# Final layer norm of the second batch's selected rows: scale and shift moved to GpSimd, last tile finished on VectorE, end-of-kernel store wait moved to the sync engine

A Trainium2 kernel in raw Bass, reviewed for correctness before it was run.

## The reference

~~~python
import numpy as np
import jax
import jax.numpy as jnp
def _softmax(x, axis=-1):
    return jax.nn.softmax(x, axis=axis)
def _gelu(x):
    return jax.nn.gelu(x, approximate=True)
def _silu(x):
    return jax.nn.silu(x)
def _sigmoid(x):
    return jax.nn.sigmoid(x)
def _layernorm(x, axis=-1, eps=1e-05):
    m = jnp.mean(x, axis=axis, keepdims=True)
    v = jnp.var(x, axis=axis, keepdims=True)
    return (x - m) / jnp.sqrt(v + eps)
def _scatter_add(tgt, idx, src, axis=0):
    return tgt.at[idx].add(src)
def _segment_sum(src, seg, n):
    return jax.ops.segment_sum(src, seg, n)
kernel_name = 'mk_seq_postln_d2_jaxref_r4_7ae0bc'
def setup_inputs(seed: int=0):
    np.random.seed(seed)
    _w = jnp.asarray
    def _L0_attn_setup():
        import jax, jax.numpy as jnp
        import numpy as np
        B, T, C, H = (4, 1024, 512, 16)
        Dh = C // H
        def _feature_map(x):
            return jax.nn.elu(x) + 1.0
        key = jax.random.key(seed)
        ks = jax.random.split(key, 7)
        s = 0.02
        return {'x': jax.random.normal(ks[0], (B, T, C), dtype=jnp.float32), 'cos': jax.random.uniform(ks[1], (T, Dh), dtype=jnp.float32), 'sin': jax.random.uniform(ks[2], (T, Dh), dtype=jnp.float32), 'Wq': jax.random.normal(ks[3], (C, C), dtype=jnp.float32) * s, 'Wk': jax.random.normal(ks[4], (C, C), dtype=jnp.float32) * s, 'Wv': jax.random.normal(ks[5], (C, C), dtype=jnp.float32) * s, 'Wo': jax.random.normal(ks[6], (C, C), dtype=jnp.float32) * s}
    _L0_attn_in = _L0_attn_setup()
    def _L0_ffn_setup():
        import jax, jax.numpy as jnp
        import numpy as np
        _FP4_LUT = jnp.array([0.0, 0.5, 1.0, 1.5, 2.0, 3.0, 4.0, 6.0, -0.0, -0.5, -1.0, -1.5, -2.0, -3.0, -4.0, -6.0], dtype=jnp.float32)
        GROUP_SIZE = 128
        EPS = 1e-06
        def _dequant_fp4(packed_i32, scales_f16, group_size):
            out_f, in_p = packed_i32.shape
            w = packed_i32.astype(jnp.uint32)
            shifts = jnp.arange(8, dtype=jnp.uint32) * 4
            nib = w[:, :, None] >> shifts & jnp.uint32(15)
            vals = _FP4_LUT[nib.astype(jnp.int32)].reshape(out_f, in_p * 8)
            s = scales_f16.astype(jnp.float32).T
            s_full = jnp.repeat(s, group_size, axis=1)
            return vals * s_full
        key = jax.random.key(seed)
        k1, k2, k3, k4, k5 = jax.random.split(key, 5)
        B, S, H, I = (4, 512, 512, 1408)
        x = jax.random.normal(k1, (B, S, H), dtype=jnp.float32)
        gate_up_packed = jax.random.randint(k2, (2 * I, H // 8), 0, 2147483647, dtype=jnp.int32)
        gate_up_scales = jax.random.uniform(k3, (H // GROUP_SIZE, 2 * I), dtype=jnp.float32).astype(jnp.float16)
        down_packed = jax.random.randint(k4, (H, I // 8), 0, 2147483647, dtype=jnp.int32)
        down_scales = jax.random.uniform(k5, (I // GROUP_SIZE, H), dtype=jnp.float32).astype(jnp.float16)
        return {'x': x, 'gate_up_packed': gate_up_packed, 'gate_up_scales': gate_up_scales, 'down_packed': down_packed, 'down_scales': down_scales}
    _L0_ffn_in = _L0_ffn_setup()
    def _L1_attn_setup():
        import jax, jax.numpy as jnp
        import numpy as np
        from jax import lax
        B, L, H = (2, 1024, 512)
        NH = 16
        DK = H // NH
        C = 64
        EPS = 1e-05
        N_LAYER = 24
        def _gla_chunk(q, k, v, gf):
            b, Ls, dk = q.shape
            dv = v.shape[-1]
            n = Ls // C
            qc = q.reshape(b, n, C, dk).transpose(1, 0, 2, 3)
            kc = k.reshape(b, n, C, dk).transpose(1, 0, 2, 3)
            vc = v.reshape(b, n, C, dv).transpose(1, 0, 2, 3)
            gc = gf.reshape(b, n, C, dk).transpose(1, 0, 2, 3)
            Bc = jnp.cumsum(gc, axis=2)
            tril = jnp.tril(jnp.ones((C, C), bool))
            def step(S, inp):
                qh, kh, vh, Bh = inp
                Blast = Bh[:, -1, :]
                D = Bh[:, :, None, :] - Bh[:, None, :, :]
                A = jnp.einsum('bid,bjd,bijd->bij', qh, kh, jnp.exp(D))
                A = jnp.where(tril, A, 0.0)
                o_intra = jnp.einsum('bij,bjv->biv', A, vh)
                o_inter = jnp.einsum('bid,bdv->biv', qh * jnp.exp(Bh), S)
                kd = kh * jnp.exp(Blast[:, None, :] - Bh)
                S_new = S * jnp.exp(Blast)[..., None] + jnp.einsum('bjd,bjv->bdv', kd, vh)
                return (S_new, o_intra + o_inter)
            S0 = jnp.zeros((b, dk, dv), q.dtype)
            _, o = lax.scan(step, S0, (qc, kc, vc, Bc))
            return o.transpose(1, 0, 2, 3).reshape(b, Ls, dv)
        key = jax.random.key(seed)
        ks = jax.random.split(key, 7)
        std = 0.02
        return {'hidden_states': jax.random.normal(ks[0], (B, L, H), jnp.float32), 'Wq': jax.random.normal(ks[1], (DK, H), jnp.float32) * std, 'Wk': jax.random.normal(ks[2], (DK, H), jnp.float32) * std, 'Wog': jax.random.normal(ks[3], (H, H), jnp.float32) * std, 'Wig': jax.random.normal(ks[4], (H, H), jnp.float32) * std, 'Wo': jax.random.normal(ks[5], (H, H), jnp.float32) * (std / np.sqrt(2 * N_LAYER)), 'g_norm_w': jnp.ones((H,), jnp.float32)}
    _L1_attn_in = _L1_attn_setup()
    def _L1_ffn_setup():
        import jax, jax.numpy as jnp
        import numpy as np
        B, S, D, DFF = (4, 1024, 512, 2048)
        CAPACITY_FACTOR = 0.5
        K = int(CAPACITY_FACTOR * S)
        key = jax.random.key(seed)
        ks = jax.random.split(key, 5)
        hidden_states = jax.random.normal(ks[0], (B, S, D), dtype=jnp.float32)
        router_weight = jax.random.normal(ks[1], (D,), dtype=jnp.float32) * 0.02
        router_bias = jnp.zeros((1,), dtype=jnp.float32)
        w1 = jax.random.normal(ks[2], (D, DFF), dtype=jnp.float32) * (1.0 / np.sqrt(D))
        b1 = jnp.zeros((DFF,), dtype=jnp.float32)
        w2 = jax.random.normal(ks[3], (DFF, D), dtype=jnp.float32) * (1.0 / np.sqrt(DFF))
        b2 = jnp.zeros((D,), dtype=jnp.float32)
        return {'hidden_states': hidden_states, 'router_weight': router_weight, 'router_bias': router_bias, 'w1': w1, 'b1': b1, 'w2': w2, 'b2': b2}
    _L1_ffn_in = _L1_ffn_setup()
    _d = {'L0_attn_x': _L0_attn_in['x'], 'L0_attn_cos': _L0_attn_in['cos'], 'L0_attn_sin': _L0_attn_in['sin'], 'L0_attn_Wq': _L0_attn_in['Wq'], 'L0_attn_Wk': _L0_attn_in['Wk'], 'L0_attn_Wv': _L0_attn_in['Wv'], 'L0_attn_Wo': _L0_attn_in['Wo'], 'L0_ffn_gate_up_packed': _L0_ffn_in['gate_up_packed'], 'L0_ffn_gate_up_scales': _L0_ffn_in['gate_up_scales'], 'L0_ffn_down_packed': _L0_ffn_in['down_packed'], 'L0_ffn_down_scales': _L0_ffn_in['down_scales'], 'L1_attn_Wq': _L1_attn_in['Wq'], 'L1_attn_Wk': _L1_attn_in['Wk'], 'L1_attn_Wog': _L1_attn_in['Wog'], 'L1_attn_Wig': _L1_attn_in['Wig'], 'L1_attn_Wo': _L1_attn_in['Wo'], 'L1_attn_g_norm_w': _L1_attn_in['g_norm_w'], 'L1_ffn_router_weight': _L1_ffn_in['router_weight'], 'L1_ffn_router_bias': _L1_ffn_in['router_bias'], 'L1_ffn_w1': _L1_ffn_in['w1'], 'L1_ffn_b1': _L1_ffn_in['b1'], 'L1_ffn_w2': _L1_ffn_in['w2'], 'L1_ffn_b2': _L1_ffn_in['b2']}
    _x0 = _d['L0_attn_x']
    _d['L0_attn_x'] = jax.random.normal(jax.random.fold_in(jax.random.key(seed), 1), (2, 1024, 512), dtype=_x0.dtype)
    del _x0
    return _d
def reference(L0_attn_x, L0_attn_cos, L0_attn_sin, L0_attn_Wq, L0_attn_Wk, L0_attn_Wv, L0_attn_Wo, L0_ffn_gate_up_packed, L0_ffn_gate_up_scales, L0_ffn_down_packed, L0_ffn_down_scales, L1_attn_Wq, L1_attn_Wk, L1_attn_Wog, L1_attn_Wig, L1_attn_Wo, L1_attn_g_norm_w, L1_ffn_router_weight, L1_ffn_router_bias, L1_ffn_w1, L1_ffn_b1, L1_ffn_w2, L1_ffn_b2):
    def _L0_attn_ref(x, cos, sin, Wq, Wk, Wv, Wo):
        import jax, jax.numpy as jnp
        import numpy as np
        B, T, C, H = (4, 1024, 512, 16)
        Dh = C // H
        def _feature_map(x):
            return jax.nn.elu(x) + 1.0
        b, t, c = x.shape
        h, dh = (H, c // H)
        def proj(W):
            y = jnp.einsum('btc,oc->bto', x, W)
            return y.reshape(b, t, h, dh).transpose(0, 2, 1, 3)
        q = _feature_map(proj(Wq))
        k = _feature_map(proj(Wk))
        v = proj(Wv)
        kv = jnp.einsum('bhtd,bhte->bhde', k, v)
        z = 1.0 / (jnp.einsum('bhtd,bhd->bht', q, k.sum(axis=2)) + 1e-06)
        out = jnp.einsum('bhtd,bhde,bht->bhte', q, kv, z)
        out = out.transpose(0, 2, 1, 3).reshape(b, t, c)
        return jnp.einsum('btc,oc->bto', out, Wo)
    def _L0_ffn_ref(x, gate_up_packed, gate_up_scales, down_packed, down_scales):
        import jax, jax.numpy as jnp
        import numpy as np
        _FP4_LUT = jnp.array([0.0, 0.5, 1.0, 1.5, 2.0, 3.0, 4.0, 6.0, -0.0, -0.5, -1.0, -1.5, -2.0, -3.0, -4.0, -6.0], dtype=jnp.float32)
        GROUP_SIZE = 128
        EPS = 1e-06
        def _dequant_fp4(packed_i32, scales_f16, group_size):
            out_f, in_p = packed_i32.shape
            w = packed_i32.astype(jnp.uint32)
            shifts = jnp.arange(8, dtype=jnp.uint32) * 4
            nib = w[:, :, None] >> shifts & jnp.uint32(15)
            vals = _FP4_LUT[nib.astype(jnp.int32)].reshape(out_f, in_p * 8)
            s = scales_f16.astype(jnp.float32).T
            s_full = jnp.repeat(s, group_size, axis=1)
            return vals * s_full
        I = gate_up_packed.shape[0] // 2
        w_gu = _dequant_fp4(gate_up_packed, gate_up_scales, GROUP_SIZE)
        w_down = _dequant_fp4(down_packed, down_scales, GROUP_SIZE)
        gate_up = jnp.einsum('bsh,oh->bso', x, w_gu)
        gate, up = (gate_up[..., :I], gate_up[..., I:])
        h = jax.nn.silu(gate) * up
        y = jnp.einsum('bsi,hi->bsh', h, w_down)
        rms = jnp.sqrt(jnp.mean(y * y, axis=-1, keepdims=True) + EPS)
        return y / rms
    def _L1_attn_ref(hidden_states, Wq, Wk, Wog, Wig, Wo, g_norm_w):
        import jax, jax.numpy as jnp
        import numpy as np
        from jax import lax
        B, L, H = (2, 1024, 512)
        NH = 16
        DK = H // NH
        C = 64
        EPS = 1e-05
        N_LAYER = 24
        def _gla_chunk(q, k, v, gf):
            b, Ls, dk = q.shape
            dv = v.shape[-1]
            n = Ls // C
            qc = q.reshape(b, n, C, dk).transpose(1, 0, 2, 3)
            kc = k.reshape(b, n, C, dk).transpose(1, 0, 2, 3)
            vc = v.reshape(b, n, C, dv).transpose(1, 0, 2, 3)
            gc = gf.reshape(b, n, C, dk).transpose(1, 0, 2, 3)
            Bc = jnp.cumsum(gc, axis=2)
            tril = jnp.tril(jnp.ones((C, C), bool))
            def step(S, inp):
                qh, kh, vh, Bh = inp
                Blast = Bh[:, -1, :]
                D = Bh[:, :, None, :] - Bh[:, None, :, :]
                A = jnp.einsum('bid,bjd,bijd->bij', qh, kh, jnp.exp(D))
                A = jnp.where(tril, A, 0.0)
                o_intra = jnp.einsum('bij,bjv->biv', A, vh)
                o_inter = jnp.einsum('bid,bdv->biv', qh * jnp.exp(Bh), S)
                kd = kh * jnp.exp(Blast[:, None, :] - Bh)
                S_new = S * jnp.exp(Blast)[..., None] + jnp.einsum('bjd,bjv->bdv', kd, vh)
                return (S_new, o_intra + o_inter)
            S0 = jnp.zeros((b, dk, dv), q.dtype)
            _, o = lax.scan(step, S0, (qc, kc, vc, Bc))
            return o.transpose(1, 0, 2, 3).reshape(b, Ls, dv)
        x = hidden_states
        q = jax.nn.softmax(x @ Wq.T, axis=-1)
        k = jax.nn.sigmoid(x @ Wk.T)
        v = x
        gf = jax.nn.log_sigmoid(-k)
        o = _gla_chunk(q, k, v, gf)
        go = o @ Wog.T + x @ Wig.T
        on = o * lax.rsqrt(jnp.mean(o * o, axis=-1, keepdims=True) + EPS) * g_norm_w
        o = on * (go * jax.nn.sigmoid(go))
        return o @ Wo.T
    def _L1_ffn_ref(hidden_states, router_weight, router_bias, w1, b1, w2, b2):
        import jax, jax.numpy as jnp
        import numpy as np
        B, S, D, DFF = (4, 1024, 512, 2048)
        CAPACITY_FACTOR = 0.5
        K = int(CAPACITY_FACTOR * S)
        b, s, d = hidden_states.shape
        scores = jnp.einsum('bsd,d->bs', hidden_states, router_weight) + router_bias[0]
        top_scores, indices = jax.lax.top_k(scores, K)
        weights = jax.nn.sigmoid(top_scores)
        selected = jnp.take_along_axis(hidden_states, indices[:, :, None], axis=1)
        h = jax.nn.gelu(jnp.einsum('bkd,df->bkf', selected, w1) + b1)
        processed = jnp.einsum('bkf,fd->bkd', h, w2) + b2
        weighted = processed * weights[:, :, None]
        flat = hidden_states.reshape(b * s, d)
        flat_idx = (indices + jnp.arange(b)[:, None] * s).reshape(-1)
        out = flat.at[flat_idx].add(weighted.reshape(b * K, d))
        return out.reshape(b, s, d)
    x = L0_attn_x
    x = _layernorm(x + _L0_attn_ref(x, L0_attn_cos, L0_attn_sin, L0_attn_Wq, L0_attn_Wk, L0_attn_Wv, L0_attn_Wo), axis=-1)
    x = _layernorm(x + _L0_ffn_ref(x, L0_ffn_gate_up_packed, L0_ffn_gate_up_scales, L0_ffn_down_packed, L0_ffn_down_scales), axis=-1)
    x = _layernorm(x + _L1_attn_ref(x, L1_attn_Wq, L1_attn_Wk, L1_attn_Wog, L1_attn_Wig, L1_attn_Wo, L1_attn_g_norm_w), axis=-1)
    x = _layernorm(x + _L1_ffn_ref(x, L1_ffn_router_weight, L1_ffn_router_bias, L1_ffn_w1, L1_ffn_b1, L1_ffn_w2, L1_ffn_b2), axis=-1)
    return x
_drawn_inputs = setup_inputs
def setup_inputs(seed=0):
    import zlib
    import numpy as np
    out = dict(_drawn_inputs(seed))
    spreads = {'L1_attn_g_norm_w': (1.0, 0.6), 'L1_ffn_b1': (0.0, 0.542), 'L1_ffn_b2': (0.0, 0.365)}
    factors = {'L0_attn_Wq': 8.0,
     'L0_attn_Wk': 8.0,
     'L0_attn_Wv': 6.115,
     'L0_attn_Wo': 6.081,
     'L1_attn_Wq': 8.0,
     'L1_attn_Wk': 8.0,
     'L1_attn_Wog': 4.808,
     'L1_attn_Wig': 2.831}
    for name, (base, spread) in spreads.items():
        noise = np.random.default_rng([zlib.crc32(name.encode()), seed]).standard_normal(out[name].shape)
        drawn = base * np.exp(spread * noise) if base else spread * noise
        out[name] = jnp.asarray(drawn.astype(out[name].dtype))
    for name, factor in factors.items():
        out[name] = (out[name] * factor).astype(out[name].dtype)
    return out
~~~

## The kernel before

This version passed the check below.

Parts that the change does not touch are left out, as marked.

~~~python
from contextlib import ExitStack
import concourse.bass as bass
from concourse import mybir
F32 = mybir.dt.float32
F32R = mybir.dt.float32r
F16 = mybir.dt.float16
I32 = mybir.dt.int32
U16 = mybir.dt.uint16
ALU = mybir.AluOpType
ACT = mybir.ActivationFunctionType
AX = mybir.AxisListType
ds = bass.ds
P = 128
NB = 2
T = 1024
C = 512
KC = C // P
BLK = 512
TB = BLK // P
NBLK = NB * T // BLK
HEADS = 16
DH = C // HEADS
HG = P // DH
LN_EPS = 1e-5
I_FF = 1408
IT = I_FF // P
NIB = 8
DN_SLOTS = 8
SIGN_AND_MAGNITUDE = -0x72000000
# ... lines 30 to 34 left out
def layer_norm_block(dve, n, r, st, mv, var, rstd, filler, s_r, s_st, s_ag, s_var, s_rstd, s_out):
# ... lines 36 to 42 left out
    dve.wait_ge(s_ag, TB * n + TB)
    dve.tensor_scalar(var[:, :], mv[:, :, 1], LN_EPS, None, ALU.add).then_inc(s_var, 1)
    dve.wait_ge(s_rstd, n + 1)
    for t in range(TB):
# ... lines 47 to 53 left out
class Constants:
    def __init__(self, nc, ctx):
        def sb(name, shape, dt=F32):
            return ctx.enter_context(nc.sbuf_tensor(name, shape, dt))
# ... lines 58 to 63 left out
        self.to_half = sb("to_half", [P, P])
        self.minus_half = sb("minus_half", [P, TB])
        self.steps = ctx.enter_context(nc.semaphore("const_steps"))
        self.ready = ctx.enter_context(nc.semaphore("const_ready"))
    def make(self, pool):
# ... lines 69 to 74 left out
        h = P // 2
        pool.memset(self.minus_half[:, :], -0.5)
        pool.memset(self.ones[:, :], 1.0)
        pool.memset(self.to_half[:, :], 0.0)
# ... lines 79 to 88 left out
        done(pool.tensor_copy(self.to_half[0:h, 0:h], self.before[0:h, 0:h]))
        done(pool.tensor_scalar(self.to_half[h:P, h:P], self.upto[h:P, h:P], -1.0, None, ALU.mult))
        v = self.head_mask[:, :].rearrange("p (h e) -> p h e", e=DH)
        done(pool.affine_select(out=v, in_=v, compare_op=ALU.is_ge, fill=0.0, base=0,
# ... lines 93 to 95 left out
class Carried:
    def __init__(self, nc, ctx):
# ... lines 98 to 100 left out
        ctx.enter_context(nc.sbuf_tensor("arena", [P, size // 4], F32))
        self.ps = ctx.enter_context(nc.psum_tensor("ps", [P, 8, 512], F32))
# ... lines 103 to 109 left out
        self.gu_scale = ctx.enter_context(nc.sbuf_tensor("gu_scale", [P, 2 * IT, KC], F32))
        self.shift = ctx.enter_context(nc.sbuf_tensor("shift", [P, 1], I32))
        self.late_st = ctx.enter_context(nc.sbuf_tensor("late_st", [P, 6], F32))
        self.late_mv = ctx.enter_context(nc.sbuf_tensor("late_mv", [P, 2], F32))
        self.late_var = ctx.enter_context(nc.sbuf_tensor("late_var", [P, 1], F32))
        self.late_rstd = ctx.enter_context(nc.sbuf_tensor("late_rstd", [P, 1], F32))
        self.last_mv = ctx.enter_context(nc.sbuf_tensor("last_mv", [P, 2], F32))
        self.last_rstd = ctx.enter_context(nc.sbuf_tensor("last_rstd", [P, 1], F32))
    def put(self, name, shape, at, dt=F32):
        return self.nc.alloc_sbuf_tensor_at(name, shape, dt, offset=self.at + int(at * 1024))
def linear_attention(nc, x_in, xT, wT, gu_packed, gu_scales, dn_packed, dn_scales, dn_parts, carried, const):
    ctx, sems = ExitStack(), []
    ctx.callback(clear_semaphores, nc, sems)
    with ctx:
        def sb(name, shape, dt=F32):
            return ctx.enter_context(nc.sbuf_tensor(name, shape, dt))
        def sem(name):
            sems.append(nc.alloc_semaphore(name))
# ... lines 128 to 131 left out
        WK, WV, WQ, WO = range(4)
        NT = T // P
# ... lines 134 to 137 left out
        SEL = 4
        PAD = 3 * SEL
# ... lines 140 to 155 left out
        SLOTS_A = 6
        SLOTS_B, LATE_CHUNK = 6, 16
# ... lines 158 to 171 left out
        KV, SMALL, PROJ, GROUP, ROWS_T = 0, 1, 4, 4, 0
        Q_BANK = (2, 3, 2, 3)
        Y_BANK = ((0, 2, 3, 1, 0, 2, 3, 1), (2, 0, 3, 1, 2, 0, 3, 1))
# ... lines 175 to 240 left out
        WARM, WARM_MORE = 9, 4
        NGU = 2 * IT
        NCHUNK = NGU + DN_SLOTS
        def nib_slot(n):
            return n % SLOTS_A if n < LATE_CHUNK else 4 + (n - LATE_CHUNK) % SLOTS_B
        def use_of_slot(n):
            held = [m for m in range(n) if nib_slot(m) == nib_slot(n)]
            return sum(KC if m < NGU else 1 for m in held + [n]), held[-1] if held else None
        @block.sync
        def _(sp):
            def packed(n):
                i = nib_slot(n)
                held = use_of_slot(n)[1]
                if held is not None:
                    sp.wait_ge(s_v, held + 1)
                elif n >= LATE_CHUNK:
# ... lines 257 to 312 left out
        def _(act):
# ... lines 314 to 322 left out
            def values(n):
# ... lines 324 to 326 left out
                out = gu_val[:, n, :, :].rearrange("p k o -> p (k o)") if n < NGU else dn_val[:, n - NGU, :]
                act.activation(out, nib[nib_slot(n)][:, :].bitcast(F16)[:, 1:2 * C:2], ACT.Copy, scale=FP16_UNBIAS).then_inc(s_v, 1)
            def key_exp(b, n):
                i = NT * b + n
# ... lines 331 to 340 left out
            def query_exp(b, h, m):
# ... lines 342 to 344 left out
                act.wait_ge(s_k, NT * (b + 1))
                act.activation(e[:, :], ps[:, Q_BANK[m], :], ACT.Relu, scale=-1.0).then_inc(s_er, 1)
                act.wait_ge(s_er, i + 1)
                act.activation(e[:, :], e[:, :], ACT.Exp, scale=-1.0).then_inc(s_eq, 1)
            def kv_high(b):
                act.wait_ge(s_kvtp, b + 1)
# ... lines 351 to 359 left out
            def normalise(b, t):
                i = NT * b + t
                r = x[2 * b + t // TB][:, t % TB, :]
                act.wait_ge(s_shf, i + 1)
                act.activation(r, r, ACT.Identity, bias=off[i % 2][:, :], scale=rstd[t % 2][:, :]).then_inc(s_out, 1)
            def rows_high(c):
                act.wait_ge(s_ft, c + 1)
# ... lines 367 to 433 left out
        def _(dve):
# ... lines 435 to 448 left out
            def nibbles(n):
# ... lines 450 to 452 left out
                dve.wait_ge(s_n1, n + 1)
                dve.tensor_scalar(nib[i][:, :], nib[i][:, :], SIGN_AND_MAGNITUDE, None, ALU.bitwise_and).then_inc(s_n2, 1)
            def keys(b, n):
                i = NT * b + n
                dve.wait_ge(s_ek, i + 1)
                done(dve.tensor_scalar(e[:, :], e[:, :], 1.0, None, ALU.min))
                dve.wait_ge(s_kvt, max(0, i - 1))
                if b:
# ... lines 461 to 488 left out
            def inverse(b, h):
                dve.wait_ge(s_z, 2 * b + h + 1)
                dve.wait_ge(s_bc, 2 * b + h)
                done(dve.tensor_scalar(inv[b][:, :], ps[:, SMALL, 0:P], 1e-6, None, ALU.add))
                dve.reciprocal(inv[b][:, :], inv[b][:, :]).then_inc(s_zi, 1)
            def normalised(b, h, g):
                dve.wait_ge(s_bc, 2 * b + h + 1)
# ... lines 496 to 509 left out
            def statistics(b, t):
# ... lines 511 to 517 left out
                dve.wait_ge(s_rstd, max(0, i - 1))
                dve.tensor_scalar(var[t % 2][:, :], mv[mv_of(b, t)][:, 1:2], LN_EPS, None, ALU.add).then_inc(s_var, 1)
            def finish(b, t):
                residual(b, t)
# ... lines 522 to 542 left out
            for b in range(NB):
                for n in range(NT):
# ... lines 545 to 550 left out
                    if b == 0:
# ... lines 552 to 557 left out
                        elif n == 6:
                            dve.wait_ge(s_ds, 16)
                            dve.tensor_scalar(dn_scale_hi[:, :].bitcast(U16), dn_scale16[:, :].bitcast(U16), 0xFFFE, None,
                                              ALU.bitwise_and).then_inc(s_dsp, 1)
                            dve.wait_ge(s_dsp, 1)
# ... lines 563 to 616 left out
        def _(pool):
# ... lines 618 to 628 left out
            for i in range(NB * NT - 1):
# ... lines 630 to 633 left out
                b, t = divmod(i, NT)
                scale = rstd[rstd_of(b, t)]
                pool.wait_ge(s_out, max(0, i - 1))
                pool.tensor_tensor(scale[:, :], var[i % 2][:, :], const.minus_half[:, 0:1], ALU.pow).then_inc(s_rstd, 1)
                if i < NB * NT - 2:
                    pool.wait_ge(s_rstd, i + 1)
                    pool.tensor_scalar(off[i % 2][:, :], mv[t % 3][:, 0:1], scale[:, :], -1.0, ALU.mult, ALU.mult).then_inc(s_shf, 1)
        @block.tensor
        def _(pe):
# ... lines 643 to 804 left out
RMS_EPS = 1e-6
class FinishRows:
# ... lines 807 to 839 left out
    def inverse_rms(self, pool, b):
        pool.wait_ge(self.s_ms, b + 1)
        pool.tensor_tensor(self.rms[:, :], self.ms[:, :], self.const.minus_half[:, :], ALU.pow).then_inc(self.s_rms, 1)
    def residual(self, dve, b, t):
        if t == 0:
# ... lines 845 to 854 left out
    def variance(self, dve, b):
# ... lines 856 to 859 left out
        dve.wait_ge(self.s_ag, TB * b + TB)
        dve.tensor_scalar(self.var[:, :], self.mv[:, :, 1], LN_EPS, None, ALU.add).then_inc(self.s_var, 1)
    def inverse_std(self, pool, b):
        pool.wait_ge(self.s_var, b + 1)
        pool.tensor_tensor(self.rstd[:, :], self.var[:, :], self.const.minus_half[:, :], ALU.pow).then_inc(self.s_rstd, 1)
    def step(self, dve, b, i):
        if i < 2 * TB:
# ... lines 867 to 877 left out
HALF = 64
DK = 32
DOWN = 2
GLA_EPS = 1e-5
D_FF = 2048
FT = D_FF // P
TOP = T // 2
NT8 = T // P
def feed_forward_to_end(nc, carried, dn_packed, dn_parts, wqkT, wogT, wigT, woT, norm_w, router_w, router_b, x3, score,
# ... lines 887 to 889 left out
    with ctx:
        def sb(name, shape, dt=F32):
            return ctx.enter_context(nc.sbuf_tensor(name, shape, dt))
        def sem(name):
            sems.append(nc.alloc_semaphore(name))
            return sems[-1]
        WQK, WIG, WOG, WO = range(4)
        NW = 4
        REP = P // DK
# ... lines 899 to 902 left out
        HS = 3
# ... lines 904 to 911 left out
        SCALES = 4
# ... lines 913 to 962 left out
        NCH = len(chunks)
        SLOTS = 3
# ... lines 965 to 968 left out
        m_raw = [put(f"mw_raw{i}", [P, 2, C], at_) for i, at_ in enumerate((8, 12, 72))]
        scores = [put("scores0", [P, T], 152), put("scores1", [P, T], 104)]
        junk = put("junk", [P, T], 156)
        diag = [put(f"diag{b}", [P, NT8, P], 16 * b) for b in range(NB)]
        xsel = [put(f"xsel{b}", [P, TB, C], 16 * b) for b in range(NB)]
        mxt_hi = put("mxt_hi", [P, KC, BLK], 132, F32R)
        mxt_lo = put("mxt_lo", [P, KC, BLK], 140, F32R)
        h_hi = [put(f"mh_hi{i}", [P, BLK], at_, F32R) for i, at_ in enumerate((188, 190, 102))]
        h_lo = [put(f"mh_lo{i}", [P, BLK], 194 + 2 * i, F32R) for i in range(HS)]
        h = [put(f"mh{i}", [P, BLK], at_) for i, at_ in enumerate((200, 84))]
        b2_sb = put("b2_sb", [P, C], 148)
        b1_sb = sb("b1_sb", [P, FT])
        pair = sb("pair", [P, NB * NT8, 2])
        counts = sb("counts", [P, 3, NT8])
        row = [sb(f"row{b}", [P, NT8], I32) for b in range(NB)]
        sel = [sb(f"sel{b}", [P, TB, 2]) for b in range(NB)]
        m_st = put("mst", [P, TB, 6], 150)
        m_mv = put("mmv", [P, TB, 2], 150 + 1 / 8)
        m_var = put("mvar", [P, TB], 150 + 2 / 8)
        m_rstd = put("mrstd", [P, TB], 150 + 3 / 8)
        m_neg = put("mneg", [P, TB], 151 + 4 / 8)
        m_shift = put("mshift", [P, TB], 151 + 5 / 8)
        m_root = put("mroot", [P, TB], 151 + 6 / 8)
        p_st = put("p_st", [P, 2, 6], 150 + 4 / 8)
        p_mv = [put(f"p_mv{i}", [P, 2, 2], 150 + (5 + i) / 8) for i in range(2)]
        p_var = [put(f"p_var{i}", [P, 2], 150 + (7 + i) / 8) for i in range(2)]
        p_rstd = [put(f"p_rstd{i}", [P, 2], 150 + (9 + i) / 8) for i in range(2)]
        m_filler = sb("mfiller", [P, 1])
        ps = carried.ps
        TOK, Y, F, AS, BC, OT = 3, 4, 5, 6, 6, 7
        D_COL = 128
        MY, H = 0, 4
        FY, FG = 0, 4
        LATE_Y = 1
        s_nw = sem("norm_w_loaded")
        s_w = [sem(f"gw_loaded{i}") for i in range(NW)]
        s_fold = sem("norm_w_folded")
        s_wh = sem("gw_hi_done")
        s_wl = sem("gw_lo_done")
        s_zero = sem("q_pair_zeroed")
        s_tp = sem("bx_transposed")
# ... lines 1010 to 1098 left out
        s_px = [sem(f"plain_loaded{i}") for i in range(SLOTS)]
        s_pout = sem("plain_rows_ready")
        s_all = [sem(f"plain_rows_stored{i}") for i in range(SLOTS)]
        m_tp = sem("mx_transposed")
        m_xth = sem("mxt_hi_done")
        m_xtl = sem("mxt_lo_done")
        m_h1 = sem("mh_projected")
        m_g = sem("gelu_done")
        m_hh = sem("mh_hi_done")
        m_hl = sem("mh_lo_done")
        m_y = sem("my_added")
        m_yt = sem("my_tile_whole")
        m_b2 = sem("b2_weighted")
        m_r = sem("mresidual_added")
        s_mst = sem("mstats_done")
        m_ag = sem("maggregated")
        m_vr = sem("mvar_ready")
        m_rs = sem("mrstd_ready")
        m_out = sem("mx_out_ready")
        m_rt = sem("mroot_ready")
        m_ng = sem("mnegated_mean_ready")
        m_sf = sem("mshift_ready")
        m_oa = sem("mx_out_ready_by_act")
        s_scat = sem("pairs_scattered")
        s_pr0 = sem("batch_0_pairs_loaded")
        s_pr = sem("batch_1_pairs_loaded")
        s_sel = sem("selected_gathered")
        s_fin = sem("selected_stored")
        rows = FinishRows(nc, x, y_sb, f_junk, const, sb, sem)
        block = ctx.enter_context(nc.Block())
        LAST = NBLK - 1
        T_AT = (8, 1, 1)
        FRONT_X, FRONT_QK, FRONT_TOK, FRONT_SUMS = 0, 1, 2, 4
        TAKE, SQUARES_LAST, ROWS, ROWS_LAST = 2, 5, 4, 6
        def transposes_at(b, j):
            if b < LAST:
                return b + 1 if j == T_AT[b] else None
            return NBLK if j == FRONT_X else None
        def unit(b, j, part):
            return 2 * (IT * b + j) + part
        def qk_bank(n):
# ... lines 1140 to 1162 left out
        NPL = NB * NT8 // 2
        NPB = NPL // NB
# ... lines 1165 to 1231 left out
            sp.wait_ge(s_y, TB * NBLK)
            sp.dma_start(b2_sb[:, :], b2.to_broadcast([P, C])).then_inc(m_b2l, 16)
            store(LAST)
            for n in range(7, NCH):
                chunk(n)
            for n in range(NBLK):
                sp.wait_ge(s_sto[n], 16 * TB)
            for k in range(NPL + 1):
                if k < NPL:
                    if k < SLOTS:
                        for n in range(NCH - SLOTS, NCH):
                            if n % SLOTS == k:
                                lower_done(sp, n)
                    else:
                        sp.wait_ge(s_all[k % SLOTS], 16 * (k // SLOTS))
                    sp.dma_start(m_raw[k % SLOTS][:, :, :], x3[2 * k:2 * k + 2, :, :].rearrange("t p c -> p t c")).then_inc(s_px[k % SLOTS], 16)
                if k >= 1:
                    sp.wait_ge(s_pout, 2 * k)
                    sp.dma_start(out[2 * k - 2:2 * k, :, :].rearrange("t p c -> p t c"), m_raw[(k - 1) % SLOTS][:, :, :]).then_inc(s_all[(k - 1) % SLOTS], 16)
            plain_stored(sp, NPL)
        @block.scalar
        def _(act):
            def weight_high(i):
                act.wait_ge(s_w[i], 32 if i == WQK else 16)
                act.activation(w_hi[i][:, :, :], w_raw[i][:, :, :], ACT.Copy).then_inc(s_wh, 1)
            def x_high(k, c):
                act.wait_ge(s_tp, KC * (k - 1) + c + 1)
                act.activation(xt_hi[k % 2][:, c, :], ps[:, x_bank(k, c), :], ACT.Copy).then_inc(s_xth, 1)
            def down_values(j):
                act.wait_ge(s_n2, j - DN_SLOTS + 1)
                act.wait_ge(s_dh, j - DN_SLOTS + 1)
                act.wait_ge(s_dl, j - DN_SLOTS + 1)
                act.activation(dn_val[:, j - DN_SLOTS, :], nib[j - DN_SLOTS][:, :].bitcast(F16)[:, 1:2 * C:2], ACT.Copy,
                               scale=FP16_UNBIAS).then_inc(s_dv, 1)
            def first_group(b, j, part):
                u = unit(b, j, part)
                act.wait_ge(s_gu, KC * u + 1)
                if part == 0:
                    act.wait_ge(s_fsg, max(0, u // 2 - 1))
                else:
                    act.wait_ge(s_h, max(0, u // 2 - 1))
                act.activation(acc[part][u // 2 % 2][:, :], ps[:, FG, :], ACT.Copy, scale=gu_scale[:, part * IT + j, 0:1]).then_inc(s_g0, 1)
            def gate_silu(b, j):
                k = IT * b + j
# ... lines 1276 to 1291 left out
            def exponentials(n):
                act.wait_ge(s_qx, n + 1)
                act.activation(kx[:, :, :], tokens(n)[:, :, DK:2 * DK], ACT.Exp, scale=-1.0).then_inc(s_ke, 1)
                act.activation(qx[:, :, :], qx[:, :, :], ACT.Exp).then_inc(s_qe, 1)
            def softplus(n):
# ... lines 1297 to 1301 left out
            def decays(n):
                act.wait_ge(s_sum, n + 1)
                act.wait_ge(s_s, TB * n)
                act.activation(decay[:, :, :, :].rearrange("p a t d -> p (a t d)"), ps[:, qk_bank(n), :], ACT.Exp, scale=-1.0)
                act.activation(grow[:, :, :].rearrange("p t d -> p (t d)"), ps[:, qk_bank(n), 0:P], ACT.Exp)
                act.activation(dec[:, :], ps[:, token_bank(n), D_COL:D_COL + TB], ACT.Exp, scale=-1.0).then_inc(s_dec, 1)
            def take_pairs(n, t):
                i = TB * n + t
# ... lines 1310 to 1335 left out
            def fold_norm_w(chunks_of_c):
                act.wait_ge(s_nw, 16)
                act.wait_ge(s_w[WO], 16)
                for c in chunks_of_c:
                    act.activation(w_hi[WO][:, c, :], w_raw[WO][:, c, :], ACT.Copy, scale=nw[:, c:c + 1]).then_inc(s_fold, 1)
            def p_high(n, m):
                act.wait_ge(s_p, KC * n + m + 1)
# ... lines 1343 to 1371 left out
            for b in range(NBLK):
                for j in range(IT):
# ... lines 1374 to 1381 left out
                    xn = transposes_at(b, j)
                    if xn is not None:
                        for c in range(KC):
                            x_high(xn, c)
# ... lines 1386 to 1473 left out
            for b in range(NB):
                if b:
                    selected_high(b)
                for j in range(FT + 1):
                    if j < FT:
                        act.wait_ge(m_h1, FT * b + j + 1)
                        act.wait_ge(m_hl, FT * b + max(0, j - 1))
                        act.activation(h[j % 2][:, :], ps[:, H + j % 4, :], ACT.Gelu_apprx_tanh, bias=b1_sb[:, j:j + 1]).then_inc(m_g, 1)
                        act.wait_ge(m_g, FT * b + j + 1)
                        act.wait_ge(m_y, (FT - 1) * b + max(0, j - HS + 1))
                        if j == 0:
                            act.wait_ge(m_yt, TB * b)
                        act.activation(h_hi[j % HS][:, :], h[j % 2][:, :], ACT.Copy).then_inc(m_hh, 1)
                    if b == 0 and j == 2:
                        pair_weights(1)
                        take_scores(1, MY + 2)
                    for n in late[0:1]:
                        upper_half(n)
                    late = late[1:]
            def selected_root(t):
                act.wait_ge(m_vr, t + 2)
                act.activation(m_root[:, t:t + 1], m_var[:, t:t + 1], ACT.Sqrt).then_inc(m_rt, 1)
            for t in range(TB - 1):
                selected_root(t)
                act.wait_ge(m_ng, t + 1)
                act.wait_ge(m_rs, t + 2)
                act.activation(m_shift[:, t:t + 1], m_neg[:, t:t + 1], ACT.Copy, scale=m_rstd[:, t:t + 1]).then_inc(m_sf, 1)
                act.wait_ge(m_sf, t + 1)
                act.activation(xsel[1][:, t, :], xsel[1][:, t, :], ACT.Identity, bias=m_shift[:, t:t + 1], scale=m_rstd[:, t:t + 1]).then_inc(m_oa, 1)
            selected_root(TB - 1)
        @block.vector
        def _(dve):
            def x_low(k, c):
                dve.wait_ge(s_xth, KC * (k - 1) + c + 1)
                dve.tensor_tensor(xt_lo[k % 2][:, c, :], ps[:, x_bank(k, c), :], xt_hi[k % 2][:, c, :].bitcast(F32), ALU.subtract).then_inc(s_xtl, 1)
            def shift_nibbles(i):
                dve.wait_ge(s_pk[i], 16)
                dve.tensor_scalar(nib[i][:, :], nib[i][:, :], shift[:, 0:1], 3, ALU.logical_shift_left, ALU.arith_shift_right).then_inc(s_n1, 1)
            def mask_nibbles(i):
                dve.wait_ge(s_n1, i + 1)
                dve.tensor_scalar(nib[i][:, :], nib[i][:, :], SIGN_AND_MAGNITUDE, None, ALU.bitwise_and).then_inc(s_n2, 1)
            def late_rows(u):
                r = x[LAST][:, TB - 1, :]
                if u == 12:
                    r = x[LAST][:, TB - 2, :]
                    dve.tensor_scalar(r, r, carried.last_mv[:, 0:1], carried.last_rstd[:, :], ALU.subtract, ALU.mult).then_inc(s_late, 1)
                elif u == 9:
# ... lines 1521 to 1525 left out
                elif u == 11:
# ... lines 1527 to 1529 left out
                    dve.wait_ge(s_late, 3)
                    dve.tensor_scalar(carried.late_var[:, :], carried.late_mv[:, 1:2], LN_EPS, None, ALU.add).then_inc(s_late, 1)
                elif u == 15:
                    dve.wait_ge(s_lrstd, 1)
# ... lines 1534 to 1569 left out
            def k_plus_one(n):
                dve.wait_ge(s_ke, n + 1)
                dve.tensor_scalar(kx[:, :, :], kx[:, :, :], 1.0, None, ALU.add).then_inc(s_k1, 1)
            def k_inverse(n):
                dve.wait_ge(s_k1, n + 1)
                dve.reciprocal(ks[:, :, :], kx[:, :, :]).then_inc(s_ks, 1)
            def k_sigmoid(n):
                k_plus_one(n)
                k_inverse(n)
            def q_normalise(n):
                dve.wait_ge(s_qe, n + 1)
                dve.tensor_reduce(q_sum[:, :], qx[:, :, :], AX.X, ALU.add).then_inc(s_qn, 1)
                dve.wait_ge(s_qn, 3 * n + 1)
                dve.reciprocal(q_inv[:, :], q_sum[:, :]).then_inc(s_qn, 1)
                dve.wait_ge(s_qn, 3 * n + 2)
                dve.tensor_tensor(qs[:, :, :], qx[:, :, :], q_inv[:, :].unsqueeze(2).to_broadcast([P, TB, DK]), ALU.mult).then_inc(s_qn, 1)
# ... lines 1586 to 1658 left out
            def variance(n):
# ... lines 1660 to 1663 left out
                dve.wait_ge(s_ag, TB * n + TB)
                dve.tensor_scalar(var[:, :], mv[:, :, 1], LN_EPS, None, ALU.add).then_inc(s_var, 1)
            def normalise(n):
                dve.wait_ge(s_rstd, n + 1)
# ... lines 1668 to 1670 left out
            def router(n):
# ... lines 1672 to 1678 left out
                for t in range(TB):
                    dve.wait_ge(s_dot, TB * n + t)
                    dve.tensor_tensor_reduce(out=router_junk[:, :], in0=x[n][:, t, :], in1=rw_sb[:, :], scale=1.0, scalar=0.0,
                                             op0=ALU.mult, op1=ALU.add, accum_out=dot[:, t:t + 1]).then_inc(s_dot, 1)
                dve.wait_ge(s_dot, TB * n + TB)
                dve.tensor_scalar(score[:, TB + TB * n:TB + TB * (n + 1)], dot[:, :], rb_sb[:, 0:1], None, ALU.add).then_inc(s_sc, 1)
            def lower_half(n):
                dve.wait_ge(m_wh, n + 1)
# ... lines 1687 to 1697 left out
            def rank(b, t):
# ... lines 1699 to 1708 left out
                for a, (lo, hi, op) in enumerate(todo):
                    dve.tensor_scalar(junk[:, lo:hi], scores[b][:, lo:hi], s_t, None, op, ALU.add,
                                      accum_out=counts[:, len(todo) - 1 - a, t:t + 1]).then_inc(s_cnt, 1)
                k += len(todo)
# ... lines 1713 to 1724 left out
            def plain_statistics(k):
# ... lines 1726 to 1734 left out
                dve.wait_ge(s_pag, 2 * k + 2)
                dve.tensor_scalar(p_var[k % 2][:, :], p_mv[k % 2][:, :, 1], LN_EPS / 4, None, ALU.add).then_inc(s_pvar, 1)
            def plain_normalise(k):
                dve.wait_ge(s_prstd, k + 1)
                w = m_raw[k % SLOTS]
                for t in range(2):
                    dve.tensor_scalar(w[:, t, :], w[:, t, :], p_mv[k % 2][:, t, 0:1], p_rstd[k % 2][:, t:t + 1], ALU.subtract,
                                      ALU.mult).then_inc(s_pout, 1)
            def selected_residual(b):
                dve.wait_ge(m_tp, KC * b + KC)
                for t in range(TB):
                    dve.tensor_scalar(xsel[b][:, t, :], xsel[b][:, t, :], 2.0, None, ALU.mult).then_inc(m_b2, 1)
                for t in range(TB):
                    dve.wait_ge(m_b2, 2 * TB * b + t + 1)
                    dve.scalar_tensor_tensor(out=xsel[b][:, t, :], in0=b2_sb[:, :], scalar=sel[b][:, t, 1:2], in1=xsel[b][:, t, :],
                                             op0=ALU.mult, op1=ALU.add).then_inc(m_b2, 1)
            def add_outputs(b):
                for t in range(TB):
                    dve.wait_ge(m_yt, TB * b + t + 1)
                    dve.wait_ge(m_b2, 2 * TB * b + TB + t + 1)
                    dve.scalar_tensor_tensor(out=xsel[b][:, t, :], in0=ps[:, MY + t, :], scalar=sel[b][:, t, 1:2], in1=xsel[b][:, t, :],
                                             op0=ALU.mult, op1=ALU.add).then_inc(m_r, 1)
            def selected_inverse(t):
                dve.wait_ge(m_rt, t + 1)
                dve.reciprocal(m_rstd[:, t:t + 1], m_root[:, t:t + 1]).then_inc(m_rs, 1)
            def finish_selected(t):
                x_ = xsel[1][:, t, :]
                dve.wait_ge(m_yt, TB + t + 1)
                dve.wait_ge(m_b2, 3 * TB + t + 1)
                dve.scalar_tensor_tensor(out=x_, in0=ps[:, MY + t, :], scalar=sel[1][:, t, 1:2], in1=x_, op0=ALU.mult, op1=ALU.add).then_inc(m_r, 1)
                if t:
                    selected_inverse(t - 1)
                dve.wait_ge(m_r, TB + t + 1)
                dve.bn_stats(m_st[:, t, :], x_).then_inc(s_mst, 1)
                dve.wait_ge(s_mst, TB + t + 1)
                dve.memset(m_filler[:, :], 0.0)
                dve.bn_aggr(m_mv[:, t, :], m_st[:, t, :]).then_inc(m_ag, 1)
                dve.wait_ge(m_ag, TB + t + 1)
                dve.tensor_scalar(m_var[:, t:t + 1], m_mv[:, t, 1:2], LN_EPS, None, ALU.add).then_inc(m_vr, 1)
                if t < TB - 1:
                    dve.tensor_scalar(m_neg[:, t:t + 1], m_mv[:, t, 0:1], -1.0, None, ALU.mult).then_inc(m_ng, 1)
            def normalise_selected(t):
                x_ = xsel[1][:, t, :]
                dve.wait_ge(m_rs, t + 2)
                dve.tensor_scalar(x_, x_, m_mv[:, t, 0:1], m_rstd[:, t:t + 1], ALU.subtract, ALU.mult).then_inc(m_out, 1)
            dve.memset(counts[:, 1, :], 0.0).then_inc(s_czero, 1)
            for b in range(NBLK):
                for j in range(IT):
                    groups(b, j, 0)
                    if b == 0:
                        late_rows(2 * j)
                        nibble_step(2 * j)
                    xn = transposes_at(b, j)
                    if xn is not None:
                        for c in range(KC):
                            x_low(xn, c)
                    if b == LAST and j == FRONT_TOK:
                        q_shift(0)
                    elif b == LAST and j == FRONT_TOK + 1:
                        q_normalise(0)
                    elif b == LAST and j == FRONT_SUMS + 1:
                        query_copies(0)
                    if 0 < b < LAST and j >= ROWS:
                        rows.step(dve, b - 1, 2 * (j - ROWS))
# ... lines 1799 to 1914 left out
            for b in range(NB):
                first, behind = ((0, PLAIN_0), (PLAIN_0, NPL))[b]
                if b == 0:
                    selected_residual(b)
                for k in range(first, behind + 1):
                    if k < behind:
                        plain_statistics(k)
                    if k > first:
                        plain_normalise(k - 1)
                if b:
                    selected_residual(b)
                if b + 1 < NB:
                    selected_low(b + 1)
                    add_outputs(b)
                    layer_norm_block(dve, b, xsel[b], m_st, m_mv, m_var, m_rstd, m_filler, m_r, s_mst, m_ag, m_vr, m_rs, m_out)
            dve.wait_ge(m_hh, FT * NB)
            dve.wait_ge(m_hl, FT * NB - 1)
            dve.wait_ge(m_y, (FT - 1) * (NB - 1) + FT - HS)
            dve.tensor_tensor(h_lo[(FT - 1) % HS][:, :], h[(FT - 1) % 2][:, :], h_hi[(FT - 1) % HS][:, :].bitcast(F32), ALU.subtract).then_inc(m_hl, 1)
            for t in range(TB):
                finish_selected(t)
            selected_inverse(TB - 1)
            normalise_selected(TB - 1)
        @block.gpsimd
        def _(pool):
            def join_o(n, t):
                i = TB * n + t
                pool.wait_ge(s_ol, i + 1)
                pool.wait_ge(s_p, KC * n)
                tile = slice(t * P, (t + 1) * P)
                pool.tensor_tensor(o_f[:, :, tile], o_hi[:, :, tile].bitcast(F32), o_lo[:, :, tile].bitcast(F32), ALU.add).then_inc(s_of, 1)
            def sum_squares(n, t):
                i = TB * n + t
                q = sq[t % 2]
                pool.wait_ge(s_of, i + 1)
                if i >= 2:
                    pool.wait_ge(s_ss, i - 1)
                pool.tensor_tensor(q[:, :, :], o_f[:, :, t * P:(t + 1) * P], o_f[:, :, t * P:(t + 1) * P], ALU.mult).then_inc(s_osq, 1)
                pool.wait_ge(s_osq, i + 1)
                pool.tensor_tensor(q[:, 0:2, :], q[:, 0:2, :], q[:, 2:4, :], ALU.add).then_inc(s_osh, 1)
                pool.wait_ge(s_osh, i + 1)
                pool.tensor_tensor(q[:, 0, :], q[:, 0, :], q[:, 1, :], ALU.add).then_inc(s_osc, 1)
            def inverse_rms(n):
                pool.wait_ge(s_ms, n + 1)
                if n >= 2:
                    pool.wait_ge(s_r, TB * (n - 1))
                pool.tensor_tensor(rms[n % 2][:, :], ms[:, :], const.minus_half[:, :], ALU.pow).then_inc(s_rms, 1)
            def inverse_std(n):
                pool.wait_ge(s_var, n + 1)
                pool.tensor_tensor(rstd[:, :], var[:, :], const.minus_half[:, :], ALU.pow).then_inc(s_rstd, 1)
            def p_low(n, m):
                pool.wait_ge(s_ph, KC * n + m + 1)
                pool.tensor_tensor(p_lo[:, m, :], sg[m][:, :], p_hi[:, m, :].bitcast(F32), ALU.subtract).then_inc(s_pl, 1)
            def scatter_pairs(b, t):
                pool.indirect_dma_start(pairs[b], bass.IndirectOffsetOnAxis(ap=row[b][:, t:t + 1], axis=0),
                                        pair[:, NT8 * b + t, :], None).then_inc(s_scat, 16)
            def load_selected(b):
                pool.wait_ge(s_scat, 16 * NT8 * (b + 1))
                pool.dma_start(sel[b][:, :, :], selected(b)).then_inc(s_pr, 16)
            def gather(b, t):
                pool.wait_ge(s_sto[2 * b], 16 * TB)
                pool.wait_ge(s_sto[2 * b + 1], 16 * TB)
                pool.indirect_dma_start(xsel[b][:, t, :], None, x3[0:NT8 * (b + 1)].rearrange("n p c -> (n p) c"),
                                        bass.IndirectOffsetOnAxis(ap=sel[b][:, t, 0:1].bitcast(I32), axis=0)).then_inc(s_sel, 16)
            def store_selected(b, t):
                pool.indirect_dma_start(out.rearrange("n p c -> (n p) c"), bass.IndirectOffsetOnAxis(ap=sel[b][:, t, 0:1].bitcast(I32), axis=0),
                                        xsel[b][:, t, :], None).then_inc(s_fin, 16)
            def plain_rstd(k):
                pool.wait_ge(s_pvar, k + 1)
                pool.tensor_tensor(p_rstd[k % 2][:, :], p_var[k % 2][:, :], const.minus_half[:, 0:2], ALU.pow).then_inc(s_prstd, 1)
            def selected_rstd():
                pool.wait_ge(m_vr, 1)
                pool.tensor_tensor(m_rstd[:, :], m_var[:, :], const.minus_half[:, :], ALU.pow).then_inc(m_rs, 1)
            def between(b, j):
                if b == 0:
# ... lines 1990 to 2013 left out
            PLAIN = 3
            STORE = 9
            ROUTE = 7
# ... lines 2017 to 2033 left out
            for b in range(NBLK):
                for j in range(IT):
# ... lines 2036 to 2041 left out
                    if b == 0 and j == 5:
                        pool.wait_ge(s_late, 4)
                        pool.tensor_tensor(carried.late_rstd[:, :], carried.late_var[:, :], const.minus_half[:, 0:1], ALU.pow).then_inc(s_lrstd, 1)
                    if b and j == (ROWS_LAST if b == LAST else ROWS) + TB - 1:
                        rows.inverse_std(pool, b - 1)
# ... lines 2047 to 2073 left out
                    scatter(0, 7)
                p_low(n, 0)
                inverse_rms(n)
                p_low(n, 1)
                if n < LAST:
                    p_low(n, 2)
            pool.wait_ge(s_pr0, 16)
            for t in range(TB):
                gather(0, t)
            inverse_std(LAST)
            for b in range(NB):
                for j in range(FT if b < NB - 1 else FT - 1):
                    pool.wait_ge(m_hh, FT * b + j + 1)
                    pool.wait_ge(m_y, (FT - 1) * b + max(0, j - HS + 1))
                    if j == 0:
                        pool.wait_ge(m_yt, TB * b)
                    pool.tensor_tensor(h_lo[j % HS][:, :], h[j % 2][:, :], h_hi[j % HS][:, :].bitcast(F32), ALU.subtract).then_inc(m_hl, 1)
                    between(b, j)
            between(NB - 1, FT - 1)
            plain_stored(pool, NPL)
            for t in range(TB - 1):
                pool.wait_ge(m_oa, t + 1)
                store_selected(1, t)
            pool.wait_ge(m_out, TB + 1)
            store_selected(1, TB - 1)
            pool.wait_ge(s_fin, 16 * TB * NB)
        @block.tensor
        def _(pe):
            def bank_left(u, c):
                if c == 0:
                    pe.wait_ge(s_g0, u)
                else:
                    pe.wait_ge(s_acc, 3 * (u - 1) + c)
            def project(b, j, part):
                u = unit(b, j, part)
                o = part * IT + j
                xn = transposes_at(b, j) if part else None
                for c in range(KC):
                    if xn is not None:
                        pe.wait_ge(s_xtl, KC * (xn - 1) + c + 1)
                    elif u:
                        bank_left(u, c)
                    if b == LAST and part:
                        if j == FRONT_QK and c == 0:
                            pe.wait_ge(s_qkf, 1)
                        if j == FRONT_TOK and c == 1:
# ... lines 2120 to 2197 left out
            def transpose_features(n, t):
# ... lines 2199 to 2209 left out
                F = feature_bank(n, t)
# ... lines 2211 to 2379 left out
            for b in range(NBLK):
                for j in range(IT):
# ... lines 2382 to 2386 left out
                    between = True
                    if xn is not None:
                        for c in range(KC):
                            bank_left(unit(b, j, 1), c)
# ... lines 2391 to 2494 left out
def transformer_two_layers(nc, x, xT, wqT, wkT, wvT, woT, gu_packed, gu_scales, dn_packed, dn_scales,
# ... lines 2496 to 2500 left out
    x3 = tiles(nc.dram_tensor("x3", [NB * T, C], F32).ap())
    dn_parts = nc.dram_tensor("down_scale_parts", [2, IT, C], F16).ap()
    pairs = [nc.dram_tensor(f"routed_pairs{b}", [T, 2], F32).ap() for b in range(NB)]
    with ExitStack() as ctx:
        const = Constants(nc, ctx)
        score = ctx.enter_context(nc.sbuf_tensor("score", [P, TB + NB * NT8], F32))
# ... lines 2507 to 2512 left out
def kernel(**inputs):
# ... lines 2514 to 2543 left out
    for name, value in laid_out.items():
        arrays[f"in_{name}"] = np.ascontiguousarray(value)
        args.append(nc.dram_tensor(f"in_{name}", value.shape, mybir.dt.from_np(value.dtype), kind="ExternalInput").ap())
    args.append(nc.dram_tensor("out", (NB * T, C), F32, kind="ExternalOutput").ap())
# ... lines 2548 to 2551 left out
~~~

## The change

The tail of the kernel normalises four tiles of selected rows and scatters them to the output. For the first three tiles, GpSimd now computes the inverse standard deviation with a power of -0.5, and the shift `-mean * rstd` from it. This frees VectorE from the reciprocals and negated means and leaves ScalarE only the `Identity` pass over each tile. The last tile keeps the shorter square root and reciprocal route through ScalarE and VectorE, with an early `Sqrt` on tile 0 to bring the table in. The sync engine, idle by then, takes over the final wait for the scattered stores.

~~~diff
--- before.py
+++ after.py
@@ -985,9 +985,8 @@
         m_st = put("mst", [P, TB, 6], 150)
         m_mv = put("mmv", [P, TB, 2], 150 + 1 / 8)
         m_var = put("mvar", [P, TB], 150 + 2 / 8)
         m_rstd = put("mrstd", [P, TB], 150 + 3 / 8)
-        m_neg = put("mneg", [P, TB], 151 + 4 / 8)
         m_shift = put("mshift", [P, TB], 151 + 5 / 8)
         m_root = put("mroot", [P, TB], 151 + 6 / 8)
         p_st = put("p_st", [P, 2, 6], 150 + 4 / 8)
         p_mv = [put(f"p_mv{i}", [P, 2, 2], 150 + (5 + i) / 8) for i in range(2)]
@@ -1115,9 +1114,9 @@
         m_vr = sem("mvar_ready")
         m_rs = sem("mrstd_ready")
         m_out = sem("mx_out_ready")
         m_rt = sem("mroot_ready")
-        m_ng = sem("mnegated_mean_ready")
+        m_rsl = sem("mlast_rstd_ready")
         m_sf = sem("mshift_ready")
         m_oa = sem("mx_out_ready_by_act")
         s_scat = sem("pairs_scattered")
         s_pr0 = sem("batch_0_pairs_loaded")
@@ -1248,8 +1247,9 @@
                 if k >= 1:
                     sp.wait_ge(s_pout, 2 * k)
                     sp.dma_start(out[2 * k - 2:2 * k, :, :].rearrange("t p c -> p t c"), m_raw[(k - 1) % SLOTS][:, :, :]).then_inc(s_all[(k - 1) % SLOTS], 16)
             plain_stored(sp, NPL)
+            sp.wait_ge(s_fin, 16 * TB * NB)
         @block.scalar
         def _(act):
             def weight_high(i):
                 act.wait_ge(s_w[i], 32 if i == WQK else 16)
@@ -1492,13 +1492,10 @@
                     late = late[1:]
             def selected_root(t):
                 act.wait_ge(m_vr, t + 2)
                 act.activation(m_root[:, t:t + 1], m_var[:, t:t + 1], ACT.Sqrt).then_inc(m_rt, 1)
+            selected_root(0)
             for t in range(TB - 1):
-                selected_root(t)
-                act.wait_ge(m_ng, t + 1)
-                act.wait_ge(m_rs, t + 2)
-                act.activation(m_shift[:, t:t + 1], m_neg[:, t:t + 1], ACT.Copy, scale=m_rstd[:, t:t + 1]).then_inc(m_sf, 1)
                 act.wait_ge(m_sf, t + 1)
                 act.activation(xsel[1][:, t, :], xsel[1][:, t, :], ACT.Identity, bias=m_shift[:, t:t + 1], scale=m_rstd[:, t:t + 1]).then_inc(m_oa, 1)
             selected_root(TB - 1)
         @block.vector
@@ -1753,30 +1750,25 @@
                     dve.wait_ge(m_yt, TB * b + t + 1)
                     dve.wait_ge(m_b2, 2 * TB * b + TB + t + 1)
                     dve.scalar_tensor_tensor(out=xsel[b][:, t, :], in0=ps[:, MY + t, :], scalar=sel[b][:, t, 1:2], in1=xsel[b][:, t, :],
                                              op0=ALU.mult, op1=ALU.add).then_inc(m_r, 1)
-            def selected_inverse(t):
-                dve.wait_ge(m_rt, t + 1)
-                dve.reciprocal(m_rstd[:, t:t + 1], m_root[:, t:t + 1]).then_inc(m_rs, 1)
             def finish_selected(t):
                 x_ = xsel[1][:, t, :]
                 dve.wait_ge(m_yt, TB + t + 1)
                 dve.wait_ge(m_b2, 3 * TB + t + 1)
                 dve.scalar_tensor_tensor(out=x_, in0=ps[:, MY + t, :], scalar=sel[1][:, t, 1:2], in1=x_, op0=ALU.mult, op1=ALU.add).then_inc(m_r, 1)
-                if t:
-                    selected_inverse(t - 1)
                 dve.wait_ge(m_r, TB + t + 1)
                 dve.bn_stats(m_st[:, t, :], x_).then_inc(s_mst, 1)
                 dve.wait_ge(s_mst, TB + t + 1)
                 dve.memset(m_filler[:, :], 0.0)
                 dve.bn_aggr(m_mv[:, t, :], m_st[:, t, :]).then_inc(m_ag, 1)
                 dve.wait_ge(m_ag, TB + t + 1)
                 dve.tensor_scalar(m_var[:, t:t + 1], m_mv[:, t, 1:2], LN_EPS, None, ALU.add).then_inc(m_vr, 1)
-                if t < TB - 1:
-                    dve.tensor_scalar(m_neg[:, t:t + 1], m_mv[:, t, 0:1], -1.0, None, ALU.mult).then_inc(m_ng, 1)
             def normalise_selected(t):
                 x_ = xsel[1][:, t, :]
-                dve.wait_ge(m_rs, t + 2)
+                dve.wait_ge(m_rt, 2)
+                dve.reciprocal(m_rstd[:, t:t + 1], m_root[:, t:t + 1]).then_inc(m_rsl, 1)
+                dve.wait_ge(m_rsl, 1)
                 dve.tensor_scalar(x_, x_, m_mv[:, t, 0:1], m_rstd[:, t:t + 1], ALU.subtract, ALU.mult).then_inc(m_out, 1)
             dve.memset(counts[:, 1, :], 0.0).then_inc(s_czero, 1)
             for b in range(NBLK):
                 for j in range(IT):
@@ -1932,9 +1924,8 @@
             dve.wait_ge(m_y, (FT - 1) * (NB - 1) + FT - HS)
             dve.tensor_tensor(h_lo[(FT - 1) % HS][:, :], h[(FT - 1) % 2][:, :], h_hi[(FT - 1) % HS][:, :].bitcast(F32), ALU.subtract).then_inc(m_hl, 1)
             for t in range(TB):
                 finish_selected(t)
-            selected_inverse(TB - 1)
             normalise_selected(TB - 1)
         @block.gpsimd
         def _(pool):
             def join_o(n, t):
@@ -2090,14 +2081,24 @@
                     pool.tensor_tensor(h_lo[j % HS][:, :], h[j % 2][:, :], h_hi[j % HS][:, :].bitcast(F32), ALU.subtract).then_inc(m_hl, 1)
                     between(b, j)
             between(NB - 1, FT - 1)
             plain_stored(pool, NPL)
-            for t in range(TB - 1):
+            def scale_and_shift(t):
+                pool.wait_ge(m_vr, t + 2)
+                pool.tensor_tensor(m_rstd[:, t:t + 1], m_var[:, t:t + 1], const.minus_half[:, 0:1], ALU.pow).then_inc(m_rs, 1)
+                pool.wait_ge(m_rs, t + 2)
+                pool.tensor_scalar(m_shift[:, t:t + 1], m_mv[:, t, 0:1], m_rstd[:, t:t + 1], -1.0, ALU.mult, ALU.mult).then_inc(m_sf, 1)
+            def store_scaled(t):
                 pool.wait_ge(m_oa, t + 1)
                 store_selected(1, t)
+            scale_and_shift(0)
+            scale_and_shift(1)
+            store_scaled(0)
+            scale_and_shift(2)
+            store_scaled(1)
+            store_scaled(2)
             pool.wait_ge(m_out, TB + 1)
             store_selected(1, TB - 1)
-            pool.wait_ge(s_fin, 16 * TB * NB)
         @block.tensor
         def _(pe):
             def bank_left(u, c):
                 if c == 0:
~~~

## The check

The check is the build for the chip, then a run in the instruction-level simulator with its race detector on. The run must end, and the outputs must be finite and agree with the reference within bounds. The ways it can end:

A. it passes
B. a data race: two accesses to the same memory (SBUF, PSUM or DRAM) that nothing orders, a PSUM bank conflict among them
C. a semaphore race: a wait that different increments can meet, or an increment or clear that is not ordered with a wait and can change what the wait sees
D. deadlock or hang: instructions wait on each other for ever, whether the build finds the cycle, the simulator stops, or the run times out
E. NaN or inf turns up in an output or on the way
F. wrong values: finite, but they differ from the reference by more than the check allows
G. a read of memory that was never written or still holds another tile's data, or an access out of bounds
H. the build refuses the kernel: no space, an operand or instruction that the hardware rules do not allow, or a check of the builder such as low-precision accumulation
I. the chip stops the program with an error

## The review, before the run

The values used are TB = 4 and NB = 2.

**Semaphore counts**
- `m_vr`: `layer_norm_block` for batch 0 adds 1, and `finish_selected(0..3)` raises it to 2..5. Pool waits `t + 2` for t = 0..2, giving 2, 3, 4. ScalarE waits 2 and 5. All values are reached, and VectorE is the only incrementer.
- `m_rs`: `selected_rstd` adds 1 and `scale_and_shift(0..2)` raises it to 2..4. Pool's own waits are 2, 3, 4, and VectorE's batch 0 wait is 1. VectorE no longer increments it, so Pool is the only incrementer.
- `m_rt`: `selected_root(0)` gives 1 and `selected_root(3)` gives 2. `dve.wait_ge(m_rt, 2)` therefore cannot pass on the warm-up root.
- `m_rsl`: one increment, one wait for 1.
- `m_sf`: three Pool increments against ScalarE waits 1..3.
- `m_oa`: three ScalarE increments against Pool waits 1..3.
- `m_out`: 4 from batch 0 plus 1, and Pool waits `TB + 1` = 5.
- `s_fin`: eight scatters of 16 make 128, and sp waits `16 * TB * NB` = 128. This is the full total, so no partial completion can satisfy it.

**Deadlock**
- Pool's order is shift 0, shift 1, store 0, shift 2, store 1, store 2, last store. Store 0 needs ScalarE's tile 0, which needs only `m_sf` 1. Shift 2 needs only `m_vr` 4, and `finish_selected` no longer waits on ScalarE or Pool.
- ScalarE's `selected_root(3)` sits behind its tile 2 pass, which needs `m_sf` 3. Pool reaches that without `m_out`.
- VectorE's last tile waits only for that root. There is no cycle.
- sp waits on `s_fin` after its last store and after `plain_stored`, and nothing later on sp is owed to Pool.

**Data ordering**
- `m_mv[:, t, 0:1]`, now read by Pool: VectorE waits `m_ag` before the variance instruction that raises `m_vr`, so Pool's wait covers both `m_mv` and `m_var`. Later `bn_aggr` calls write other columns.
- `m_rstd`, columns 0..2: this is the place that deserves the least trust, because Pool now overwrites what VectorE read for batch 0. Pool's `m_vr` wait is met by a VectorE instruction issued after those reads. The batch 0 stores, issued by Pool before this tail, must also wait on batch 0's `m_out`.
- Pool write then Pool read of `m_rstd`: `pool.wait_ge(m_rs, t + 2)` separates them. That is the completion wait the Trainium skill's "GPSIMD Engine Reference" asks for when one core reads what another wrote; here each partition reads only its own value.
- `m_rstd`, column 3: in this tail, written only by VectorE's reciprocal and read after `m_rsl`. Other engines touch other bytes of `m_rstd` in this tail.
- `m_shift`: Pool writes it and ScalarE reads it after `m_sf`. That wait also covers `m_rstd`, since Pool waited on `m_rs` first.
- `m_shift` storage at 151 + 5/8 KiB overlaps neither `p_rstd1` at 151 + 2/8 nor `m_root` at 151 + 6/8. Earlier users are behind the late `m_hh` and `m_vr` waits.
- `xsel[1][:, t, :]`: the residual, then `bn_stats`, are waited on by VectorE through `m_r` and `s_mst` before `m_vr`. ScalarE's in-place write therefore follows both.
- `m_root[:, 0:1]` is written and never read, which is harmless.

**End of kernel**
Pool leaves with stores in flight, but sp holds until all 128 arrive. Semaphores are cleared after the block closes. The previous version already cleared semaphores last waited on by several engines, so that clear must follow a join of the engines.

**Legality and numerics**
- Both Pool instructions have the same form as the pair in `linear_attention`: `pow` with `minus_half[:, 0:1]`, then `mult, mult` by a pointer scalar and -1.0. All operands are in SBUF.
- `(x - mean) * rstd` equals `x * rstd + (-mean * rstd)`, so the values agree apart from rounding.
- `m_neg`, `m_ng` and `selected_inverse` have no remaining use in the code shown. The semaphore count is unchanged.

Chances: A 93, B 2.5, C 1.5, D 1, E 0.3, F 0.7, G 0.3, H 0.5, I 0.2.
Forecast: A

## The result

The version passed the check. It also gave the right result on a Trainium2 chip.

## Why

The run passed and was right on the chip. No run with a part left out is shown, so the slips below are argued from the code and marked "not run". TB is 4 and NB is 2.

**Inverse deviation, columns 0 to 2.** Pool writes `m_rstd[:, t:t + 1]` after `pool.wait_ge(m_vr, t + 2)`. Batch 0's `layer_norm_block` gives `m_vr` one increment for all four tiles, so 2, 3 and 4 belong to tiles 0, 1 and 2 of batch 1. The raising instruction follows VectorE's batch 0 reads of `m_rstd` on the same in-order queue, so those reads come before Pool's overwrite. It also follows `dve.wait_ge(m_ag, TB + t + 1)`, so the same wait covers `m_mv`, which Pool now reads as well. With `t + 1`, tile 0 could have been served by batch 0's count and read old variance (not run).

**Pool reading its own result.** `pool.wait_ge(m_rs, t + 2)` stands between the power and the shift. Pool's batch 0 increment is the first, so the threshold means this tile's power has completed. ScalarE waits only on `m_sf`, and that is enough for both operands: the shift starts only after the scale is complete.

**The warm-up root.** `selected_root(0)` raises `m_rt` to 1 and `selected_root(TB - 1)` to 2. `dve.wait_ge(m_rt, 2)` is therefore met only once column 3 of `m_root` is written. A threshold of 1 would have allowed a read of column 3 before its write. The former `t + 1`, which is 4, would have waited for ever on two increments (both not run).

**Order on Pool.** In code order Pool runs `scale_and_shift(2)`, then `store_scaled(1)`, then `store_scaled(2)`, then the wait on `m_out`. ScalarE runs its tile 2 pass, which waits for `m_sf` 3, and then the last root. VectorE's last tile waits for that root. Each need is served by an earlier line of the other engine. Had `store_scaled(2)` stood before `scale_and_shift(2)`, Pool would have waited for `m_oa` 3 while ScalarE waited for `m_sf` 3, which Pool had not yet reached (not run).

**The separate semaphore `m_rsl`.** It leaves Pool as the only incrementer of `m_rs`. It is not what saves the order: the last reciprocal already comes after `m_rt` 2, hence after ScalarE's tile 2 pass, `m_sf` 3 and `m_rs` 4.

**The final wait.** The eight scatters of 16 raise `s_fin` to 128, and `sp.wait_ge(s_fin, 16 * TB * NB)` asks for all of it. It stands after every store sp issues. Placed before the loop over `k`, it would have blocked the plain stores that Pool awaits in `plain_stored(pool, NPL)` ahead of its tail (not run).

**Instructions and numbers.** The power and the two-multiply `tensor_scalar` on Pool appear in the same form in `linear_attention`, which built and passed before the change. The shift is still `-mean * rstd`, and the passing run shows the rounding difference is within bounds.

**Not settled.** The lines that order earlier users of the arena at `m_shift`'s offset against Pool, now its writer, are left out, as are batch 0's stores. No timing is shown.

## On a chip

A simulator pass does not by itself show that back-to-back instructions on one engine see each other's results on silicon; the Trainium skill's "GPSIMD Engine Reference" says consecutive Pool instructions are no barrier between its cores, and its VectorE page reports stale same-engine reads without a semaphore. Here the code puts `pool.wait_ge(m_rs, t + 2)` and `dve.wait_ge(m_rsl, 1)` between the write and the same engine's read of `m_rstd`, though on Pool each partition reads only its own value, and the chip run gave the right result.

## The review in hindsight

The forecast was right. The deciding step was counting each semaphore's increments, with batch 0's where it has any, above all "`dve.wait_ge(m_rt, 2)` therefore cannot pass on the warm-up root", together with the walk through Pool's interleaved order that found no cycle.

One step is thin. "Earlier users are behind the late `m_hh` and `m_vr` waits" names no earlier user and quotes no line. The change moves the first write of `m_shift` from ScalarE to Pool, so the ordering against earlier contents of those bytes had to be established again for the new engine. The statement that batch 0's stores "must also wait" on `m_out` is likewise an inference; the order of the `m_rstd` overwrite did not depend on it, since the `m_vr` wait already supplies it.

## What to carry to other kernels

When a step moves to another engine, recount every semaphore it touched from the value left by earlier batches, and check that the new writer's wait also covers the previous readers of the buffer. When a warm-up instruction shares a semaphore with the real one, the consumer's threshold must count both. When an engine's stores and computations are interleaved, place each wait in code order on every engine involved and look for a wait placed ahead of the work that serves it.
